# A change to a kernel

A Trainium2 kernel in raw Bass. Each change is traced through the code before it is run; then its result is given, and at the end why.

## The inputs

From the reference program:

~~~python
kernel_name = 'mk_metaformer_d2_conv_nhwc768_r4_f30307'
~~~

The reference program's inputs, by name, type and shape:

~~~text
x: float32 [4, 32, 32, 192]
L0_conv_qkv_w: float32 [576, 192]
L0_conv_qkv_b: float32 [576]
L0_conv_proj_w: float32 [192, 192]
L0_conv_proj_b: float32 [192]
L0_conv_rel_pos_h: float32 [63, 16]
L0_conv_rel_pos_w: float32 [63, 16]
L0_ffn_gate_w: float32 [8, 192]
L0_ffn_gate_bank: float32 [8, 192, 384]
L0_ffn_up_bank: float32 [8, 192, 384]
L0_ffn_down_bank: float32 [8, 384, 192]
L1_conv_qkv_w: float32 [576, 192]
L1_conv_qkv_b: float32 [576]
L1_conv_proj_w: float32 [192, 192]
L1_conv_proj_b: float32 [192]
L1_conv_rel_pos_h: float32 [63, 16]
L1_conv_rel_pos_w: float32 [63, 16]
L1_ffn_ln1_g: float32 [192]
L1_ffn_ln1_b: float32 [192]
L1_ffn_in_w: float32 [576, 192]
L1_ffn_in_b: float32 [576]
L1_ffn_out_w: float32 [192, 192]
L1_ffn_out_b: float32 [192]
L1_ffn_mlp_w1: float32 [192, 768]
L1_ffn_mlp_b1: float32 [768]
L1_ffn_mlp_w2: float32 [768, 192]
L1_ffn_mlp_b2: float32 [192]
L1_ffn_ln2_g: float32 [192]
L1_ffn_ln2_b: float32 [192]
L1_ffn_gate_w: float32 [4, 192]
L1_ffn_gate_b: float32 [4]
L1_ffn_exp_w1: float32 [4, 192, 768]
L1_ffn_exp_b1: float32 [4, 768]
L1_ffn_exp_w2: float32 [4, 768, 192]
L1_ffn_exp_b2: float32 [4, 192]
~~~

## The kernel

This version passes the check below. Parts that the changes do not touch are left out, as marked.

~~~python
from contextlib import ExitStack
import numpy as np
import concourse.bass as bass
from concourse import mybir
F32 = mybir.dt.float32
F16 = mybir.dt.float16
U32 = mybir.dt.uint32
ALU = mybir.AluOpType
ACT = mybir.ActivationFunctionType
AX = mybir.AxisListType
B, SIDE, C, NH, HD = 4, 32, 192, 12, 16
L = SIDE * SIDE
T = B * L
P = 128
TILES = T // P
CHUNK = 512
C0, C1 = P, C - P
GROUPS = 3
GH = NH // GROUPS
GW = GH * HD
KT = L // P
# ... lines 22 to 29 stand in the diff
R_LOW = 97
R_END = R_LOW + HD
QUARTERS = 4
def ts(i, n):
    return bass.ts(i, n)
class Pool:
    def __init__(self, nc, name):
        self.nc, self.name, self.stack, self.sems = nc, name, ExitStack(), []
    def __enter__(self):
        return self
    def __exit__(self, *what):
        if what[0] is None:
            nc, sems = self.nc, self.sems
            with nc.Block() as block:
                @block.sync
                def _(sp):
                    for s in sems:
                        sp.sem_clear(s)
        self.stack.close()
    def sb(self, name, width, dt=F32, parts=P):
        return self.stack.enter_context(self.nc.sbuf_tensor(f"{self.name}_{name}", [parts, width], dt))
    def ps(self, name, width=CHUNK):
        return self.stack.enter_context(self.nc.psum_tensor(f"{self.name}_{name}", [P, width], F32))
    def sem(self, name):
        s = self.stack.enter_context(self.nc.semaphore(f"{self.name}_{name}"))
        self.sems.append(s)
        return s
def linker(engine, sem):
    count = [0]
# ... lines 59 to 63 left out
def layer_norm(nc, name, src, eps, stats, turned_to, ident, gain=None, shift=None, parts=None, inner=None, direct=False):
    with Pool(nc, name) as m:
        mean, mdiff, vsum, var, std, rstd = (m.sb(n, TILES) for n in ("mean", "mdiff", "vsum", "var", "std", "rstd"))
        s_stats, s_chain, s_std = m.sem("stats"), m.sem("chain"), m.sem("std")
        s_norm, s_turned, s_evac = m.sem("norm"), m.sem("turned"), m.sem("evac")
        s_stored = m.sem("stored")
# ... lines 70 to 79 left out
                def moments(turn):
                    link(dve.tensor_tensor(mean[:, :], half[:, 1, :], half[:, 4, :], ALU.add))
                    link(dve.tensor_tensor(mdiff[:, :], half[:, 1, :], half[:, 4, :], ALU.subtract))
                    link(dve.tensor_tensor(vsum[:, :], half[:, 2, :], half[:, 5, :], ALU.add))
                    link(dve.tensor_tensor(mdiff[:, :], mdiff[:, :], mdiff[:, :], ALU.mult))
                    link(dve.tensor_scalar(vsum[:, :], vsum[:, :], 1.0 / C, eps, ALU.mult, ALU.add))
                    link(dve.scalar_tensor_tensor(out=var[:, :], in0=mdiff[:, :], scalar=0.25, in1=vsum[:, :],
                                                  op0=ALU.mult, op1=ALU.add))
                    link(dve.tensor_scalar(mean[:, :], mean[:, :], 0.5, None, ALU.mult))
                    dve.wait_ge(s_std, turn + 1)
                    link(dve.reciprocal(rstd[:, :], std[:, :]))
                    link(dve.tensor_tensor(std[:, :], rstd[:, :], rstd[:, :], ALU.mult))
                    link(dve.tensor_tensor(std[:, :], std[:, :], var[:, :], ALU.mult))
                    link(dve.tensor_scalar(std[:, :], std[:, :], -0.5, 1.5, ALU.mult, ALU.add))
                    link(dve.tensor_tensor(rstd[:, :], rstd[:, :], std[:, :], ALU.mult))
# ... lines 95 to 201 left out
def qkv(nc, name, parts, vt, w, scratch):
    rel = "rel_h" in w
# ... lines 204 to 207 left out
    with Pool(nc, name) as m:
# ... lines 209 to 211 left out
        bqk, bias, bv = m.sb("bqk", GROUPS), m.sb("bias", GROUPS), m.sb("bv", C)
        scale, gain = m.sb("scale", 1), m.sb("gain", 1)
# ... lines 214 to 218 left out
        s_w, s_b, s_tab, s_init, s_tabs = m.sem("w"), m.sem("b"), m.sem("tab"), m.sem("init"), m.sem("tabs")
        s_wh, s_wl, s_bias = m.sem("wh"), m.sem("wl"), m.sem("bias")
        s_qk, s_qt, s_hi, s_lo, s_st = m.sem("qk"), m.sem("qt"), m.sem("hi"), m.sem("lo"), m.sem("st")
        s_v, s_vt = m.sem("v"), m.sem("vt")
        s_rel, s_rhi, s_rlo = m.sem("rel"), m.sem("rhi"), m.sem("rlo")
# ... lines 224 to 235 left out
        with nc.Block() as block:
# ... lines 237 to 277 left out
            def _(pool):
                pool.memset(scale[0:GW, :], float(HD) ** -0.5).then_inc(s_init, 1)
                pool.memset(scale[GW:P, :], 1.0).then_inc(s_init, 1)
# ... lines 281 to 377 left out
            def _(act):
# ... lines 379 to 382 left out
                for c in range(CHUNKS):
                    for g in range(GROUPS):
# ... lines 385 to 390 left out
                        for buf, rows in ((queries, slice(0, GW)), (keys, slice(GW, P))):
                            act.activation(buf[rows, at(c, g)], qp[n % 2][rows, :], ACT.Identity,
                                           bias=bias[rows, g:g + 1], scale=gain[rows, 0:1]).then_inc(s_hi, 1)
# ... lines 394 to 400 left out
                for g in range(GROUPS):
                    for k in range(2):
                        if g:
                            act.wait_ge(s_rst[k], g * 256)
                        for qq in range(8):
                            n = g * 16 + 8 * k + qq
                            act.wait_ge(s_rel, n + 1)
                            src, out, _ = rel_views(rp[qq % 4], rhi[k], rhi[k], k, qq)
                            act.activation(out, src, ACT.Identity).then_inc(s_rhi, 1)
# ... lines 410 to 413 left out
def row_bank(bank, k, j):
    if k == 0:
        return bank[:, :].rearrange("p (b s j x) -> p j b s x", b=B, s=2, j=4)[:, j]
    return bank[:, j * P:(j + 1) * P].rearrange("p (n y) -> p n y", y=QSIDE)
def rel_views(bank, part, high, k, qq):
    half, first = qq // 4, qq % 4 * 4
    if k == 0:
        src = bank[:, :].rearrange("p (b s m) -> p b s m", b=B, s=2)
        where = [t[:, :].rearrange("p (b u s m) -> p u b s m", b=B, u=2, s=2)[
            :, half, :, :, first * QSIDE:(first + 4) * QSIDE] for t in (part, high)]
    else:
        src = bank[:, :].rearrange("p (j n y) -> p n y j", j=4, y=QSIDE)
# ... lines 426 to 432 stand in the diff
        ka = [m.sb(f"ka{u}", 2 * L, F16) for u in range(RING)]
        halves = 2 if rel else 1
        RANK = 64 if rel else HD
        qm = [m.sb(f"qm{u}", halves * L, F16) for u in range(RING)]
        km = [m.sb(f"km{u}", L, F16) for u in range(RING)]
        vs = [m.sb(f"vs{u}", 2 * KT * 32) for u in range(RING)]
        osb = [m.sb(f"o{u}", CHUNK) for u in range(RING)]
        pr = [[m.sb(f"p{h}{k}", L) for k in range(2)] for h in range(2)]
# ... lines 441 to 448 stand in the diff
        s_ones = m.sem("ones")
        s_ld = [m.sem(f"ld{u}") for u in range(RING)]
        s_lm = [m.sem(f"lm{u}") for u in range(RING)]
        s_vs, s_mm, s_mx = m.sem("vs"), m.sem("maxprod"), m.sem("maxima")
        s_chain = m.sem("chain")
        s_m16, s_row, s_qm = m.sem("m16"), m.sem("maxrow"), m.sem("qamax")
        s_s, s_e, s_pv = m.sem("scores"), m.sem("exp"), m.sem("pv")
        s_o, s_at = m.sem("out"), [m.sem(f"maxplaced{k}") for k in range(2)]
        s_st = [m.sem(f"st{u}") for u in range(RING)]
# ... lines 458 to 462 left out
        def queries(h, version, first, count):
            at = (h * versions + version) * L + first
            return slice(at, at + count)
        def load(sp, pair, u):
            heads = bass.ds(pair * 2, 2)
            for part, row in ((0, R_QK), (1, R_QK + HD), (0, R_LOW)):
                sp.dma_start(ka[u][row:row + HD, :].rearrange("p (h n) -> p h n", h=2),
                             scratch["qk"][1, heads, part, :, :].rearrange("h r n -> r h n")).then_inc(s_ld[u], 16)
            if not rel:
                for part, row in ((0, R_QK), (0, R_QK + HD), (1, R_LOW)):
                    sp.dma_start(qa[u][row:row + HD, :].rearrange("p (h n) -> p h n", h=2),
                                 scratch["qk"][0, heads, part, :, :].rearrange("h r n -> r h n")
                                 ).then_inc(s_ld[u], 16)
                return
            for h in range(2):
# ... lines 478 to 483 left out
                for k in range(2):
                    for half in range(2):
                        row = R_REL + 2 * QSIDE * k
# ... lines 487 to 489 left out
                        sp.dma_start(dst, src.broadcast_to([2 * QSIDE, 2, L])).then_inc(s_ld[u], 16)
        def load_maxima(sp, pair, u):
            for h in range(2):
                head = bass.ds(pair * 2 + h, 1)
                base = 64 * h
                sp.dma_start(km[u][base:base + HD, :],
                             scratch["qk"][1, head, 0, :, :].rearrange("a r n -> (a r) n")).then_inc(s_lm[u], 16)
                src = scratch["qk"][0, head, 0, :, :].rearrange("a r n -> (a r) n").unsqueeze(1)
                sp.dma_start(qm[u][base:base + HD, :].rearrange("p (v n) -> p v n", v=halves),
                             src.broadcast_to([HD, halves, L])).then_inc(s_lm[u], 16)
# ... lines 500 to 504 left out
                for half in range(2):
                    row = base + (2 + half) * HD
                    src = scratch["rel"][head, 1, half, 0].rearrange("a r n -> (a r) n").unsqueeze(1)
                    sp.dma_start(qm[u][row:row + QSIDE, :].rearrange("p (v n) -> p v n", v=halves),
                                 src.broadcast_to([QSIDE, halves, L])).then_inc(s_lm[u], 16)
        def place_rows(sp, pair, u):
            sp.wait_ge(s_qm, pair + 1)
            for v in range(versions):
                for h in range(2):
# ... lines 514 to 526 stand in the diff
        def free(item, pair):
            if item[1] == "row":
                return s_qm, pair + (item[0] + 1)
            return s_mx, (pair + item[0]) * MAXES + (item[1] + 1)
        def use_bank(pe, pair, pos, item, u, skip=()):
            started = pair is None
            g = pos if started else len(START) + len(USES) * u + pos
            if item[1] == "row":
# ... lines 535 to 545 left out
            bank, q = mps[g % 3], 0 if started else pair
            v = (u + item[0]) % RING
            if item[1] == "row":
                pe.wait_ge(s_m16, q + (item[0] + 1))
                ins = pe.matmul(bank[0:2 * KT, 0:P], m16[:, :], ident16, start=True, stop=True)
                ins.then_inc(s_row, 1)
            else:
                n = item[1]
                h, qi, c = n % 2, n // 4, n // 2 % 2
                rows = slice(64 * h, 64 * h + RANK)
                q0 = (c if rel else 0) * L + qi * P
                ins = pe.matmul(bank[:, :], qm[v][rows, q0:q0 + P], km[v][rows, c * CHUNK:(c + 1) * CHUNK],
                                start=True, stop=True)
                ins.then_inc(s_mm, 1)
        def score(pe, pair, u, h, kt, first=False):
            if kt == 0:
                pe.wait_ge(s_at[0], (pair + 1) * 32)
            if not first:
                pe.wait_ge(s_e, pair * 16 + (2 * kt + h - 1))
            version = kt * P // Q if rel else 0
            if rel and kt == Q // P:
                pe.wait_ge(s_at[1], (pair + 1) * (32 * (versions - 1)))
            kcol = slice(h * L + kt * P, h * L + (kt + 1) * P)
            for c in range(2):
                ins = pe.matmul(sps[h][:, c * CHUNK:(c + 1) * CHUNK], ka[u][0:R_END, kcol],
                                qa[u][0:R_END, queries(h, version, c * CHUNK, CHUNK)], start=True, stop=True)
            ins.then_inc(s_s, 1)
        def weigh(pe, pair, u, kt):
            pe.wait_ge(s_e, pair * 16 + (2 * kt + 2))
            if kt == 0:
                pe.wait_ge(s_vs, pair * 2 + 2)
                pe.wait_ge(s_o, pair + 1)
            for h in range(2):
                for c in range(2):
                    row = 32 * (2 * h + c)
                    ins = pe.matmul(ops[row:row + 32, :], vs[u][:, (h * KT + kt) * 32:(h * KT + kt + 1) * 32],
                                    pr[h][kt % 2][:, c * CHUNK:(c + 1) * CHUNK], start=kt == 0, stop=kt == KT - 1)
            ins.then_inc(s_pv, 1)
        def pe_pair(pe, turn, pair, u, skip=()):
            pos = 0
            def maxima(steps):
                nonlocal pos
                for item in steps:
                    if item[0] not in skip:
                        if item == (2, 0):
# ... lines 591 to 613 stand in the diff
            dve.wait_ge(s_mm, pair * MAXES + (n + 1))
            dve.tensor_reduce(mx[:, n:n + 1], bank[:, :], AX.X, ALU.max).then_inc(s_mx, 1)
            if n < MAXES - 1:
                return
            dve.wait_ge(s_mx, pair * MAXES + MAXES)
# ... lines 619 to 622 left out
            dve.tensor_scalar(m16[:, :], m32[:, :], -1.0, None, ALU.mult).then_inc(s_m16, 1)
        def act_row(act, pair, u, bank):
            act.wait_ge(s_row, pair + 1)
            act.activation(mrow[u][:, :], bank[0:2 * KT, 0:P], ACT.Copy).then_inc(s_qm, 1)
        def dve_pair(dve, pair, u, skip=()):
            for item in USES:
                if item[0] not in skip and item[1] != "row":
                    dve_max(dve, pair + item[0], item[1], bank_of(u, item))
        def stage_values(pool, pair, u):
            src = vt[:, ts(pair, KT * 2 * HD)].rearrange("p (k f) -> p k f", k=KT)
# ... lines 633 to 643 stand in the diff
                    load_maxima(sp, u, u)
                    for h in range(2 if rel else 0):
                        sp.dma_start(ka[u][R_REL:R_QK, h * L:(h + 1) * L], hot).then_inc(s_ld[u], 16)
                    load(sp, u, u)
                def refill(it, u, last):
# ... lines 649 to 654 left out
                load_maxima(sp, RING, 0)
                place_rows(sp, 1, 1)
                with sp.Fori(1, LAST) as it:
                    for u in range(RING):
                        refill(it, u, False)
# ... lines 660 to 679 stand in the diff
                pe.wait_ge(s_lm[0], 16 * MAX_LOADS + CONST)
                for pos, item in enumerate(START):
                    if item == (1, 0):
                        pe.wait_ge(s_lm[1], 16 * MAX_LOADS + CONST)
                    use_bank(pe, None, pos, item, 0)
                pe.wait_ge(s_ld[0], 16 * LOADS + CONST)
                score(pe, 0, 0, 0, 0, first=True)
                score(pe, 0, 0, 1, 0, first=True)
                with pe.Fori(0, LAST) as it:
                    for u in range(RING):
# ... lines 690 to 695 stand in the diff
                    ones = vs[u][:, :].rearrange("p (k f) -> p k f", f=32)
                    dve.memset(ones[:, :, HD:32], 1.0).then_inc(s_ones, 1)
                    dve.memset(ka[u][R_MAX:R_MAX + 1, :], 1.0).then_inc(s_ones, 1)
                    if not rel:
                        for buf in (qa, ka):
                            dve.memset(buf[u][R_REL:R_QK, :], 0.0).then_inc(s_ones, 1)
# ... lines 702 to 717 stand in the diff
                    act.wait_ge(s_s, pair * 16 + (2 * kt + h + 1))
                    if kt >= 2:
                        act.wait_ge(s_pv, pair * KT + (kt - 1))
                    act.activation(pr[h][kt % 2][:, :], sps[h][:, :], ACT.Exp).then_inc(s_e, 1)
                def sums(turn, pair, u):
                    act.wait_ge(s_pv, pair * KT + KT)
                    act.wait_ge(s_st[u], (turn + 1) * 16)
                    act.activation(osb[u][:, :], ops[:, :], ACT.Copy).then_inc(s_o, 1)
                def store(pair, u):
                    act.wait_ge(s_o, pair + 2)
# ... lines 728 to 744 stand in the diff
                with act.Fori(1, LAST) as it:
                    for u in range(RING):
                        act_pair(it, it * RING + u, u)
                for u in range(RING):
# ... lines 749 to 843 stand in the diff
        self.xt, self.w, self.experts, self.bias, self.b2 = xt, w, experts, bias, b2
        self.iota = iota.unsqueeze(1).broadcast_to([P, 4, E8])
        self.gw = [m.sb("gw0", 32), m.sb("gw1", 32, parts=C1)]
        self.gb = m.sb("gb", experts) if bias is not None else None
        self.b2s = m.sb("b2", experts * C) if b2 is not None else None
        self.logits, self.value, self.comb, self.scaled = (
            m.sb(n, TILES * E8) for n in ("logits", "value", "comb", "scaled"))
        self.one = m.sb("one", TILES)
# ... lines 852 to 855 left out
        self.s_gw, self.s_pad, self.s_begin = m.sem("gw"), m.sem("gwpad"), m.sem("begin")
        self.s_l, self.s_copy, self.s_turned = m.sem("logit"), m.sem("lcopy"), m.sem("lturned")
        self.s_read, self.s_exp, self.s_chain = m.sem("gread"), m.sem("gexp"), m.sem("gchain")
        self.loads = 2 + (bias is not None) + (b2 is not None)
        self.count = (4 if bias is None else 2) + 10 + 5 + (3 if bias is None else 2) + 2
# ... lines 861 to 916 left out
    def exp(self, act):
        act.wait_ge(self.s_begin, 2 + (self.experts < E8))
        act.activation(self.value[:, :], self.value[:, :], ACT.Exp).then_inc(self.s_exp, 1)
    def steps(self, dve, chunk, res):
        done = [0]
# ... lines 922 to 977 left out
W_SCALE = 64.0
def feed_forward(nc, name, parts, room, res, blocks, mt, w_up, w_down, ident, gate_bank=None, b_up=None, gate=None,
                 b_down=None, stats=None, final=None):
# ... lines 981 to 1009 left out
        s_down, s_y, s_bias = m.sem("down"), m.sem("y"), m.sem("bias")
# ... lines 1011 to 1052 left out
            def _(pool):
                if gates:
                    gates.clear(pool)
# ... lines 1056 to 1251 left out
def turn(nc, name, src, parts, ident):
    xa_hi, xa_lo, xb = parts
    with Pool(nc, name) as m:
# ... lines 1255 to 1257 left out
        with nc.Block() as block:
            @block.tensor
            def _(pe):
                for n in range(TILES // 4):
                    if n >= 2:
                        pe.wait_ge(s_lo, 2 * n - 2)
                    for j in range(4):
                        t = 4 * n + j
                        pe.transpose(t0[n % 2][:, j * P:(j + 1) * P], src[:, t * C:t * C + C0], ident)
                        ins = pe.transpose(t1[n % 2][0:C1, j * P:(j + 1) * P], src[:, t * C + C0:(t + 1) * C], ident)
                    ins.then_inc(s_t, 1)
            @block.scalar
            def _(act):
                for n in range(TILES // 4):
                    act.wait_ge(s_t, n + 1)
                    cols = slice(n * CHUNK, (n + 1) * CHUNK)
                    act.activation(xa_hi[:, cols], t0[n % 2][:, :], ACT.Identity).then_inc(s_hi, 1)
                    act.activation(xb[0:C1, cols], t1[n % 2][0:C1, :], ACT.Identity).then_inc(s_hi, 1)
            @block.vector
            def _(dve):
                for n in range(TILES // 4):
                    cols = slice(n * CHUNK, (n + 1) * CHUNK)
                    dve.wait_ge(s_hi, 2 * n + 2)
                    dve.tensor_tensor(xa_lo[:, cols], t0[n % 2][:, :], xa_hi[:, cols], ALU.subtract).then_inc(s_lo, 1)
                    dve.tensor_tensor(xb[C1:P, cols], t1[n % 2][0:C1, :], xb[0:C1, cols],
                                      ALU.subtract).then_inc(s_lo, 1)
def build(nc, a, out, stop=99):
    with ExitStack() as ctx:
        def sb(name, width, dt=F32, parts=P):
            return ctx.enter_context(nc.sbuf_tensor(name, [parts, width], dt))
        x = sb("x", TILES * C)
        y = sb("y", TILES * C)
        vt = sb("vt", TILES * C)
        xt = [sb("xt0", T), sb("xt1", T)]
        ident, ident16 = sb("ident", P), sb("ident16", P, F16)
        iota, cols = sb("iota", 8), sb("cols", 8)
        stats = sb("stats", TILES * 6)
        scratch = {
            "qk": nc.dram_tensor("qk_parts", [2, B * NH, 2, HD, L], F16, kind="Internal").ap(),
            "rel": nc.dram_tensor("rel_parts", [B * NH, 2, 2, 2, QSIDE, L], F16, kind="Internal").ap(),
# ... lines 1298 to 1303 stand in the diff
            with nc.Block() as block:
                @block.vector
                def _(dve):
                    for n in range(4):
                        dve.wait_ge(s_x[n], 16)
                        for t in range(8 * n, 8 * n + 8):
                            dve.bn_stats(stats[:, ts(t, 6)], x[:, ts(t, C)]).then_inc(s_bn, 1)
                @block.sync
                def _(sp):
                    for n in range(4):
                        sp.dma_start(x[:, n * 8 * C:(n + 1) * 8 * C].rearrange("p (t f) -> p t f", t=8),
                                     a["x"][n * 8 * P:(n + 1) * 8 * P, :].rearrange("(t p) f -> p t f", p=P)
                                     ).then_inc(s_x[n], 16)
                    sp.dma_start(ident[:, :], a["ident"]).then_inc(s_in, 16)
                    sp.dma_start(ident16[:, :], a["ident16"]).then_inc(s_in, 16)
                    sp.dma_start(iota[:, :], a["iota"].broadcast_to([P, 8])).then_inc(s_in, 16)
                    for k, key in enumerate(("ln1_g", "ln1_b", "ln2_g", "ln2_b")):
                        sp.dma_start(cols[:, 2 * k:2 * k + 1], a[key][0:C0, :]).then_inc(s_in, 16)
                        sp.dma_start(cols[0:C1, 2 * k + 1:2 * k + 2], a[key][C0:C, :]).then_inc(s_in, 16)
                    sp.wait_ge(s_in, 11 * 16)
        idn = ident[:, :]
        def thirds(tile):
            wide = tile[:, :].bitcast(F16)
            return [wide[:, T * k:T * (k + 1)] for k in range(3)]
        parts = thirds(vt)
        hidden = [t[:, :].bitcast(F16) for t in xt]
        room = [t[:, 0:T].bitcast(F16) for t in (xt[0], xt[1], y)]
        stages = []
        def conv(l):
            w = {k: a[f"{l}_{k}"] for k in ("wqk", "bqk", "wv", "bv", "rel_h", "rel_w")}
# ... lines 1334 to 1342 stand in the diff
                                           gate=dict(xt=xt, w=a["f0_gate"], experts=8, iota=iota[:, :]),
                                           stats=stats))
        conv("c1")
        w1 = {k: a[f"f1_{k}"] for k in ("wqk", "bqk", "wv", "bv")}
        def hidden_qkv():
            with nc.sbuf_tensor("f1_parts", [P, TILES * C], F32) as wide:
                layer_norm(nc, "h", y, 1e-5, stats, xt, idn, gain=cols[:, 0:2], shift=cols[:, 2:4],
# ... lines 1350 to 1357 stand in the diff
                                         parts=parts))
        stages.append(lambda: feed_forward(nc, "moe", parts, hidden, y, 4, 6, a["exp_w1"], a["exp_w2"], idn, b_up=a["exp_b1"],
                                           gate=dict(xt=xt, w=a["f1_gate"], experts=4, iota=iota[:, :], bias=a["f1_gate_b"],
                                                     b2=a["exp_b2"]), final=(x, out)))
        for s in stages[:stop]:
            s()
def _attn(inputs, l, qkv_w, qkv_b, proj_w, proj_b):
    w, bias = np.asarray(inputs[qkv_w]), np.asarray(inputs[qkv_b])
    q, k, v = w[0:C], w[C:2 * C], w[2 * C:]
    bq, bk = bias[0:C], bias[C:2 * C]
    groups = [slice(GW * g, GW * (g + 1)) for g in range(GROUPS)]
# ... lines 1369 to 1404 left out
    row, column = (np.equal.outer(np.arange(QSIDE), t) for t in (token % Q // QSIDE, token % QSIDE))
# ... lines 1406 to 1421 left out
~~~

## The check

Each version is built for the chip and then run in the instruction-level simulator with its race detector on. The run must end, and the outputs must be finite and agree with the reference within bounds. A version can fail by a data race, a semaphore race, a deadlock, NaN or inf, wrong values, a read of memory that it has not written, or a refusal by the build. The simulator fills memory that was never written with NaN and refuses most reads of bytes that still belong to an earlier tile.

## Change 1, to the kernel above

~~~diff
--- before.py
+++ after.py
@@ -22,8 +22,8 @@
 QSIDE = SIDE // 2
 Q = QSIDE * QSIDE
 PAIRS = B * NH // 2
-EARLY_HEADS = (B - 1) * NH
 RING = 3
+HALF, HALVES = C // 2, 2 * B
 R_REL = 0
 R_QK = 64
 R_MAX = 96
@@ -426,7 +426,8 @@
         where = [t[:, :].rearrange("p (n s y x) -> p s n y x", s=2, y=QSIDE, x=QSIDE)[
             :, half, :, :, first:first + 4] for t in (part, high)]
     return src, where[0], where[1]
-def attention(nc, name, vt, rel, scratch, hot, ident16, room=None, spots=None):
+def attention(nc, name, vt, rel, scratch, hot, ident16, by_pool, res, wo, bo, stats=None, room=None, spots=None, spare=None,
+              ctx=None):
     with Pool(nc, name) as m:
         versions = QUARTERS if rel else 1
         qa = room or [m.sb(f"qa{u}", 2 * L, F16) for u in range(RING)]
@@ -441,8 +442,23 @@
         mx = m.sb("mx", 2 * KT * 2)
         m32, m16 = m.sb("m32", 2 * KT), m.sb("m16", 2 * KT, F16)
         mrow = [m.sb(f"mrow{u}", P, F16, parts=2 * KT) for u in range(RING)]
-        z, rz = m.sb("z", CHUNK), m.sb("rz", CHUNK)
-        s_z, s_rz, s_rzst = m.sem("z"), m.sem("rz"), m.sem("rzst")
+        z, rz = m.sb("z", 64, parts=HALF), m.sb("rz", 64, parts=HALF)
+        num, inv = ([spare[0:HALF, k * L:(k + 1) * L] for k in range(2)] if spare is not None else
+                    [m.sb(f"t{k}", L, parts=HALF)[:, :] for k in range(2)])
+        xh, xl = ctx or [m.sb(f"x{k}", HALVES * L, F16, parts=HALF)[:, :] for k in range(2)]
+        pw = m.sb("pw", 2 * C, parts=HALF)
+        pwh, pwl = (m.sb(n, 2 * C, F16, parts=HALF) for n in ("pwh", "pwl"))
+        bias = m.sb("bias", C)
+        s_rz = m.sem("rz")
+        by_sync = {k: m.sem(f"{k}sync") for k in ("z", "rzst", "numinv")}
+        past = by_pool["past"]
+        by_pool["past"] += HALVES - 1
+        s_mul, s_xh, s_x = m.sem("mul"), m.sem("xh"), m.sem("x")
+        s_mul7, s_xh7, s_x7 = ([m.sem(f"{n}{c}") for c in range(2)] for n in ("mullast", "xhlast", "xlast"))
+        s_pw, s_pwh, s_pwl, s_bias = m.sem("pw"), m.sem("pwh"), m.sem("pwl"), m.sem("bias")
+        s_y, s_add, s_bn = m.sem("y"), m.sem("add"), m.sem("bn")
+        heads = scratch["o"].rearrange("a (h c r) n -> (a h) c r n", h=2, c=2)
+        zheads = scratch["rz"].rearrange("(h c) n -> h (c n)", c=2)
         sps = [m.ps(f"s{h}", L) for h in range(2)]
         mps = [m.ps(f"m{k}") for k in range(3)]
         ops = m.ps("o")
@@ -514,13 +530,12 @@
                     sp.dma_start(qa[u][R_MAX:R_MAX + 1, queries(h, v, 0, L)],
                                  mrow[u][h * KT:(h + 1) * KT, :]).then_inc(s_at[v > 0], 16)
         EARLY = 14
-        counts = [(2, 0, 0, 0)] + (KT - 2) * [(0, 2, 2, 0)] + [(0, 2, 2, 2)]
         ROWS = 5
         items, PLAN = [(1, n) for n in range(EARLY, MAXES)] + [(2, n) for n in range(EARLY)], []
-        for kt in range(KT):
-            PLAN.append([[items.pop(0) for _ in range(c)] for c in counts[kt]])
-            if kt == ROWS:
-                PLAN[kt][2] += [(1, "row")]
+        for step in range(1, KT + 1):
+            PLAN.append([[items.pop(0) for _ in range(2)] for _ in range(2)])
+            if step == ROWS:
+                PLAN[-1][1] += [(1, "row")]
         assert not items
         USES = [item for steps in PLAN for step in steps for item in step]
         START = [(0, n) for n in range(MAXES)] + [(0, "row")] + [(1, n) for n in range(EARLY)]
@@ -591,23 +606,17 @@
                             pe.wait_ge(s_lm[(u + 2) % RING], (turn + (u + 2) // RING + 1) * (16 * MAX_LOADS) + CONST)
                         use_bank(pe, pair, pos, item, u, skip)
                     pos += 1
-            for kt in range(KT):
-                if kt:
-                    score(pe, pair, u, 0, kt)
-                maxima(PLAN[kt][0])
-                if kt:
-                    score(pe, pair, u, 1, kt)
-                maxima(PLAN[kt][1])
-                if kt:
-                    weigh(pe, pair, u, kt - 1)
-                if kt == KT - 1 and 1 not in skip:
+            for step in range(1, KT + 1):
+                if step < KT:
+                    for h in range(2):
+                        score(pe, pair, u, h, step)
+                elif 1 not in skip:
                     pe.wait_ge(s_ld[(u + 1) % RING], (turn + (u + 1) // RING + 1) * (16 * LOADS) + CONST)
-                    score(pe, pair + 1, (u + 1) % RING, 0, 0)
-                maxima(PLAN[kt][2])
-            weigh(pe, pair, u, KT - 1)
-            if 1 not in skip:
-                score(pe, pair + 1, (u + 1) % RING, 1, 0)
-            maxima(PLAN[KT - 1][3])
+                    for h in range(2):
+                        score(pe, pair + 1, (u + 1) % RING, h, 0)
+                maxima(PLAN[step - 1][0])
+                weigh(pe, pair, u, step - 1)
+                maxima(PLAN[step - 1][1])
         def bank_of(u, item):
             return mps[(len(START) + len(USES) * u + USES.index(item)) % 3]
         def dve_max(dve, pair, n, bank):
@@ -633,11 +642,78 @@
             for h in range(2):
                 dst = vs[u][:, h * KT * 32:(h + 1) * KT * 32].rearrange("p (k f) -> p k f", k=KT)
                 pool.tensor_copy(dst[:, :, 0:HD], src[:, :, h * HD:(h + 1) * HD]).then_inc(s_vs, 1)
+        def sums_of(i):
+            return row_sums(scratch)[bass.ds(i * (4 * RING), 4 * RING), :].rearrange("r (q n) -> r q n", n=64)
+        def load_sums(queue, i, s):
+            queue.dma_start(z[:, :], sums_of(i)).then_inc(s["z"], 16)
+            for c in range(2):
+                queue.dma_start(num[:, c * CHUNK:(c + 1) * CHUNK], heads[bass.ds(i * (2 * RING), 2 * RING), c, 0:HD, :]
+                                ).then_inc(s["numinv"], 16)
+        def load_inverses(queue, i, done, s, stored):
+            queue.wait_ge(s_rz, done)
+            queue.dma_start(scratch["rz"][bass.ds(i * (4 * RING), 4 * RING), :].rearrange("r (q n) -> r q n", n=64),
+                            rz[:, :]).then_inc(s["rzst"], 16)
+            queue.wait_ge(s["rzst"], stored * 16)
+            queue.dma_start(inv, zheads[bass.ds(i * (2 * RING), 2 * RING), :].unsqueeze(1).broadcast_to(
+                [2 * RING, HD, L])).then_inc(s["numinv"], 16)
+        def invert(dve, s, done):
+            dve.wait_ge(s["z"], done * 16)
+            dve.reciprocal(rz[:, :], z[:, :]).then_inc(s_rz, 1)
+        def project(pe):
+            pe.wait_ge(s_pwl, 1)
+            pe.wait_ge(s_e, PAIRS * 16)
+            for i in range(TILES // 2):
+                b = i // (KT // 2)
+                if i % (KT // 2) == 0 and b < B - 1:
+                    pe.wait_ge(s_x, 2 * b + 2)
+                elif b == B - 1 and i % 2 == 0:
+                    pe.wait_ge(s_x, HALVES - 1)
+                    pe.wait_ge(s_x7[i % (KT // 2) // 2], 1)
+                if i >= 4:
+                    pe.wait_ge(s_add, i - 3)
+                bank = yp[i % 4]
+                for t in range(2 * i, 2 * i + 2):
+                    out = bank[:, t % 2 * C:(t % 2 + 1) * C]
+                    for j in range(2):
+                        at = slice((2 * b + j) * L + t % KT * P, (2 * b + j) * L + (t % KT + 1) * P)
+                        w = slice(j * C, (j + 1) * C)
+                        pe.matmul(out, xh[:, at], pwh[:, w], start=j == 0, stop=False)
+                        pe.matmul(out, xh[:, at], pwl[:, w], start=False, stop=False)
+                        ins = pe.matmul(out, xl[:, at], pwh[:, w], start=False, stop=j == 1)
+                ins.then_inc(s_y, 1)
+        def add(dve, i):
+            dve.wait_ge(s_y, i + 1)
+            if i % 2 == 0:
+                dve.wait_ge(s_bias, i // 2 + 1)
+            cols = slice(2 * i * C, 2 * (i + 1) * C)
+            dve.scalar_tensor_tensor(out=res[:, cols], in0=yp[i % 4][:, 0:2 * C], scalar=1.0 / W_SCALE,
+                                     in1=res[:, cols], op0=ALU.mult, op1=ALU.add).then_inc(s_add, 1)
+            if i:
+                moments(dve, i - 1)
+        def moments(dve, i):
+            if stats is None:
+                return
+            dve.wait_ge(s_add, i + 1)
+            for t in range(2 * i, 2 * i + 2):
+                dve.bn_stats(stats[:, ts(t, 6)], res[:, ts(t, C)]).then_inc(s_bn, 1)
+        def scale_last(engine, c):
+            cols = slice(c * CHUNK, (c + 1) * CHUNK)
+            engine.wait_ge(by_sync["numinv"], 48)
+            engine.tensor_tensor(num[:, cols], num[:, cols], inv[:, cols], ALU.mult).then_inc(s_mul7[c], 1)
+        def low_last(engine, c):
+            cols, at = slice(c * CHUNK, (c + 1) * CHUNK), slice((HALVES - 1) * L + c * CHUNK,
+                                                                (HALVES - 1) * L + (c + 1) * CHUNK)
+            engine.wait_ge(s_xh7[c], 1)
+            engine.tensor_tensor(xl[:, at], num[:, cols], xh[:, at], ALU.subtract).then_inc(s_x7[c], 1)
+        yp = [sps[k // 2][:, k % 2 * CHUNK:(k % 2 + 1) * CHUNK] for k in range(4)]
         LAST = PAIRS // RING - 1
         LATE = [()] * (RING - 2) + [(2,), (1, 2)]
         with nc.Block() as block:
             @block.sync
             def _(sp):
+                for j in range(2):
+                    sp.dma_start(pw[:, j * C:(j + 1) * C], wo[j * HALF:(j + 1) * HALF, :]).then_inc(s_pw, 16)
+                sp.dma_start(bias[:, :], bo.broadcast_to([P, C])).then_inc(s_pw, 16)
                 for u in range(RING):
                     for h in range(2 if rel else 0):
                         sp.dma_start(km[u][64 * h + HD:64 * h + 64, :], spots).then_inc(s_lm[u], 16)
@@ -660,20 +736,37 @@
                 for u in range(RING):
                     refill(LAST, u, u == RING - 1)
                 place_rows(sp, PAIRS - 1, RING - 1)
+                sp.wait_ge(s_x, HALVES - 1)
                 for u in range(RING):
-                    sp.wait_ge(s_st[u], 16 * (EARLY_HEADS // 2 // RING + 1))
-                sp.dma_start(z[0:2 * EARLY_HEADS, :], row_sums(scratch)[0:2 * EARLY_HEADS, :]).then_inc(s_z, 16)
-                sp.wait_ge(s_rz, 1)
-                sp.dma_start(scratch["rz"][0:2 * EARLY_HEADS, :], rz[0:2 * EARLY_HEADS, :]).then_inc(s_rzst, 16)
-                sp.wait_ge(s_rzst, 16)
+                    sp.wait_ge(s_st[u], 16 * (PAIRS // RING + 1))
+                load_sums(sp, HALVES - 1, by_sync)
+                load_inverses(sp, HALVES - 1, HALVES, by_sync, 1)
             @block.gpsimd
             def _(pool):
                 for u in range(RING):
                     stage_values(pool, u, u)
+                pool.wait_ge(s_pw, 3 * 16)
+                for n in range(TILES // 4):
+                    tiles = res[:, 4 * n * C:4 * (n + 1) * C].rearrange("p (t f) -> p t f", t=4)
+                    pool.tensor_tensor(tiles, tiles, bias[:, :].unsqueeze(1).broadcast_to([P, 4, C]),
+                                       ALU.add).then_inc(s_bias, 1)
                 with pool.Fori(1, PAIRS // RING) as it:
                     for u in range(RING):
                         pool.wait_ge(s_pv, it * (KT * RING) + KT * (u + 1 - RING))
                         stage_values(pool, it * RING + u, u)
+                    for u in range(RING):
+                        pool.wait_ge(s_st[u], it * 16 + 16)
+                    load_sums(pool, it - 1, by_pool)
+                    load_inverses(pool, it - 1, it, by_pool, it + past)
+                    pool.wait_ge(by_pool["numinv"], it * 48 + past * 48)
+                    pool.tensor_tensor(num, num, inv, ALU.mult).then_inc(s_mul, 1)
+                    pool.wait_ge(s_mul, it)
+                    pool.tensor_copy(xh[:, ts(it - 1, L)], num).then_inc(s_xh, 1)
+                    pool.wait_ge(s_xh, it)
+                    pool.tensor_tensor(xl[:, ts(it - 1, L)], num, xh[:, ts(it - 1, L)], ALU.subtract).then_inc(s_x, 1)
+                    pool.wait_ge(s_x, it)
+                scale_last(pool, 1)
+                low_last(pool, 1)
             @block.tensor
             def _(pe):
                 pe.wait_ge(s_ones, ONES)
@@ -690,6 +783,7 @@
                         pe_pair(pe, it, it * RING + u, u)
                 for u in range(RING):
                     pe_pair(pe, LAST, LAST * RING + u, u, LATE[u])
+                project(pe)
             @block.vector
             def _(dve):
                 for u in range(RING):
@@ -702,16 +796,32 @@
                 for u in range(RING):
                     dve.sem_inc(s_st[u], 16)
                 dve.sem_inc(s_o, 1)
+                dve.wait_ge(s_pwh, 1)
+                dve.scalar_tensor_tensor(out=pwl[:, :], in0=pw[:, :], scalar=W_SCALE, in1=pwh[:, :],
+                                         op0=ALU.mult, op1=ALU.subtract).then_inc(s_pwl, 1)
                 for pos, item in enumerate(START):
                     if item[1] != "row":
                         dve_max(dve, item[0], item[1], mps[pos % 3])
-                with dve.Fori(0, LAST) as it:
+                for u in range(RING):
+                    dve_pair(dve, u, u)
+                with dve.Fori(1, LAST) as it:
                     for u in range(RING):
+                        if u == 1:
+                            invert(dve, by_pool, it + past)
                         dve_pair(dve, it * RING + u, u)
                 for u in range(RING):
+                    if u == 1:
+                        invert(dve, by_pool, LAST + past)
                     dve_pair(dve, LAST * RING + u, u, LATE[u])
-                dve.wait_ge(s_z, 16)
-                dve.reciprocal(rz[0:2 * EARLY_HEADS, :], z[0:2 * EARLY_HEADS, :]).then_inc(s_rz, 1)
+                for i in range(TILES // 2):
+                    if i == 4:
+                        invert(dve, by_sync, 1)
+                    if i == 8:
+                        scale_last(dve, 0)
+                        low_last(dve, 0)
+                    add(dve, i)
+                moments(dve, TILES // 2 - 1)
+                dve.wait_ge(s_add, TILES // 2)
             @block.scalar
             def _(act):
                 def exp(pair, kt, h):
@@ -728,17 +838,17 @@
                     act.dma_start(scratch["o"][bass.ds(pair, 1)].rearrange("a p n -> (a p) n"),
                                   osb[u][:, :]).then_inc(s_st[u], 16)
                 def act_pair(turn, pair, u, first=False, last=False):
-                    exp(pair, 0, 0)
-                    if not first:
-                        sums(turn - (u == 0), pair - 1, (u - 1) % RING)
                     for kt in range(KT):
-                        if kt:
-                            exp(pair, kt, 0)
-                        exp(pair, kt, 1)
+                        for h in range(2):
+                            exp(pair, kt, h)
+                        if kt == 0 and not first:
+                            sums(turn - (u == 0), pair - 1, (u - 1) % RING)
                         if kt == 1 and not first:
                             store(pair - 1, (u - 1) % RING)
                         if kt == ROWS and not last:
                             act_row(act, pair + 1, (u + 1) % RING, bank_of(u, (1, "row")))
+                act.wait_ge(s_pw, 3 * 16)
+                act.activation(pwh[:, :], pw[:, :], ACT.Identity, scale=W_SCALE).then_inc(s_pwh, 1)
                 act_row(act, 0, 0, mps[START.index((0, "row")) % 3])
                 for u in range(RING):
                     act_pair(0, u, u, first=u == 0)
@@ -749,95 +859,12 @@
                     act_pair(LAST, LAST * RING + u, u, last=u == RING - 1)
                 sums(LAST, PAIRS - 1, RING - 1)
                 store(PAIRS - 1, RING - 1)
-                for u in range(RING):
-                    act.wait_ge(s_st[u], 16 * (PAIRS // RING + 1))
+                for c in range(2):
+                    act.wait_ge(s_mul7[c], 1)
+                    act.activation(xh[:, (HALVES - 1) * L + c * CHUNK:(HALVES - 1) * L + (c + 1) * CHUNK],
+                                   num[:, c * CHUNK:(c + 1) * CHUNK], ACT.Copy).then_inc(s_xh7[c], 1)
 def row_sums(scratch):
     return scratch["o"].rearrange("a (s r) n -> (a s) r n", r=32)[:, HD, :]
-def project(nc, name, res, w, b, scratch, stats=None):
-    with Pool(nc, name) as m:
-        rows = 2 * (B * NH - EARLY_HEADS)
-        z, rz = m.sb("z", P), m.sb("rz", P)
-        pw = [m.sb("pw0", C), m.sb("pw1", C, parts=C1)]
-        bias = m.sb("bias", C)
-        groups = T // CHUNK
-        num = [[m.sb(f"num{k}{n}", CHUNK, parts=(C0, C1)[k]) for k in range(2)] for n in range(groups)]
-        inv = [[m.sb(f"inv{k}{n}", CHUNK, parts=(C0, C1)[k]) for k in range(2)] for n in range(groups)]
-        yp = [m.ps(f"y{u}") for u in range(4)]
-        s_w, s_z, s_rz, s_rzst = m.sem("w"), m.sem("z"), m.sem("rz"), m.sem("rzst")
-        s_ld = [m.sem(f"ld{n}") for n in range(groups)]
-        s_at, s_y, s_add, s_bias, s_bn = (m.sem(n) for n in ("at", "y", "add", "bias", "bn"))
-        heads = scratch["o"].rearrange("a (h c r) n -> (a h) c r n", h=2, c=2)
-        zheads = scratch["rz"].rearrange("(h c) n -> h c n", c=2)
-        with nc.Block() as block:
-            @block.sync
-            def _(sp):
-                sp.dma_start(z[0:4 * rows, :], row_sums(scratch)[2 * EARLY_HEADS:, :].rearrange(
-                    "r (q n) -> r q n", n=P)).then_inc(s_z, 16)
-                sp.dma_start(pw[0][:, :], w[0:C0, :]).then_inc(s_w, 16)
-                sp.dma_start(pw[1][:, :], w[C0:C, :]).then_inc(s_w, 16)
-                sp.dma_start(bias[:, :], b.broadcast_to([P, C])).then_inc(s_w, 16)
-                for n in range(groups):
-                    if n == EARLY_HEADS // NH * 2:
-                        sp.wait_ge(s_rz, 1)
-                        sp.dma_start(scratch["rz"][2 * EARLY_HEADS:, :].rearrange("r (q n) -> r q n", n=P),
-                                     rz[0:4 * rows, :]).then_inc(s_rzst, 16)
-                        sp.wait_ge(s_rzst, 16)
-                    for k, (h0, hs) in enumerate(((0, 8), (8, 4))):
-                        at = slice(n // 2 * NH + h0, n // 2 * NH + h0 + hs)
-                        sp.dma_start(num[n][k][:, :], heads[at, n % 2, 0:HD, :]).then_inc(s_ld[n], 16)
-                        sp.dma_start(inv[n][k][:, :],
-                                     zheads[at, n % 2, :].unsqueeze(1).broadcast_to([hs, HD, CHUNK])
-                                     ).then_inc(s_ld[n], 16)
-            @block.gpsimd
-            def _(pool):
-                pool.wait_ge(s_w, 3 * 16)
-                for n in range(groups):
-                    tiles = res[:, 4 * n * C:4 * (n + 1) * C].rearrange("p (t f) -> p t f", t=4)
-                    pool.tensor_tensor(tiles, tiles, bias[:, :].unsqueeze(1).broadcast_to([P, 4, C]),
-                                       ALU.add).then_inc(s_bias, 1)
-                    pool.wait_ge(s_bias, n + 1)
-            @block.vector
-            def _(dve):
-                def scale(n):
-                    dve.wait_ge(s_ld[n], 64)
-                    for k in range(2):
-                        dve.tensor_tensor(num[n][k][:, :], num[n][k][:, :], inv[n][k][:, :],
-                                          ALU.mult).then_inc(s_at, 1)
-                def moments(n):
-                    if stats is None:
-                        return
-                    dve.wait_ge(s_add, 2 * n + 2)
-                    for t in range(4 * n, 4 * n + 4):
-                        dve.bn_stats(stats[:, ts(t, 6)], res[:, ts(t, C)]).then_inc(s_bn, 1)
-                dve.wait_ge(s_z, 16)
-                dve.reciprocal(rz[0:4 * rows, :], z[0:4 * rows, :]).then_inc(s_rz, 1)
-                for n in range(groups):
-                    if n == 0:
-                        scale(0)
-                    if n + 1 < groups:
-                        scale(n + 1)
-                    dve.wait_ge(s_bias, n + 1)
-                    for i in range(2 * n, 2 * n + 2):
-                        dve.wait_ge(s_y, i + 1)
-                        pair = res[:, 2 * i * C:2 * (i + 1) * C]
-                        dve.tensor_tensor(pair, pair, yp[i % 4][:, 0:2 * C], ALU.add).then_inc(s_add, 1)
-                    if n:
-                        moments(n - 1)
-                moments(groups - 1)
-            @block.tensor
-            def _(pe):
-                pe.wait_ge(s_w, 3 * 16)
-                for n in range(groups):
-                    pe.wait_ge(s_at, 2 * n + 2)
-                    for i in range(2 * n, 2 * n + 2):
-                        if i >= 4:
-                            pe.wait_ge(s_add, i - 3)
-                        for t in range(2 * i, 2 * i + 2):
-                            for k in range(2):
-                                ins = pe.matmul(yp[i % 4][:, t % 2 * C:(t % 2 + 1) * C],
-                                                num[n][k][:, t % 4 * P:(t % 4 + 1) * P], pw[k][:, :],
-                                                start=k == 0, stop=k == 1)
-                        ins.then_inc(s_y, 1)
 E8 = 8
 class Gates:
     def __init__(self, m, xt, w, experts, iota, bias=None, b2=None):
@@ -1298,6 +1325,7 @@
             "o": nc.dram_tensor("o_sums", [B * NH // 2, P, CHUNK], F32, kind="Internal").ap(),
             "rz": nc.dram_tensor("rz_rows", [2 * B * NH, CHUNK], F32, kind="Internal").ap(),
         }
+        by_pool = {"past": 0} | {k: ctx.enter_context(nc.semaphore(f"{k}_by_pool")) for k in ("z", "rzst", "numinv")}
         with Pool(nc, "start") as m:
             s_in, s_bn = m.sem("in"), m.sem("bn")
             s_x = [m.sem(f"x{n}") for n in range(4)]
@@ -1334,9 +1362,8 @@
             w["own"] = a["own"]
             stages.append(lambda: layer_norm(nc, l + "ln", x, 1e-6, stats, xt, idn, parts=thirds(y), direct=True))
             stages.append(lambda: qkv(nc, l + "qkv", thirds(y), vt, w, scratch))
-            stages.append(lambda: attention(nc, l + "att", vt, True, scratch, a["hot"], ident16[:, :], room,
-                                            a["spots"]))
-            stages.append(lambda: project(nc, l + "proj", x, a[f"{l}_wo"], a[f"{l}_bo"], scratch, stats))
+            stages.append(lambda: attention(nc, l + "att", vt, True, scratch, a["hot"], ident16[:, :], by_pool, x, a[f"{l}_wo"],
+                                            a[f"{l}_bo"], stats, room, a["spots"], spare=y[:, T:T + 2 * L]))
         conv("c0")
         stages.append(lambda: layer_norm(nc, "f0ln", x, 1e-5, stats, xt, idn, parts=parts))
         stages.append(lambda: feed_forward(nc, "f0", parts, hidden, x, 8, 3, a["f0_up"], a["f0_down"], idn, gate_bank=a["f0_bank"],
@@ -1350,8 +1377,8 @@
                            parts=thirds(wide), inner=x)
                 qkv(nc, "f1qkv", thirds(wide), vt, w1, scratch)
         stages.append(hidden_qkv)
-        stages.append(lambda: attention(nc, "f1att", vt, False, scratch, None, ident16[:, :]))
-        stages.append(lambda: project(nc, "f1proj", y, a["f1_wo"], a["f1_bo"], scratch))
+        stages.append(lambda: attention(nc, "f1att", vt, False, scratch, None, ident16[:, :], by_pool, y, a["f1_wo"], a["f1_bo"],
+                                        ctx=[t[0:HALF, :] for t in hidden]))
         stages.append(lambda: turn(nc, "f1turn", y, parts, idn))
         stages.append(lambda: feed_forward(nc, "mlp", parts, hidden, y, 1, 6, a["mlp_w1"], a["mlp_w2"], idn, b_up=a["mlp_b1"], b_down=a["mlp_b2"], stats=stats))
         stages.append(lambda: layer_norm(nc, "xm", y, 1e-5, stats, xt, idn, gain=cols[:, 4:6], shift=cols[:, 6:8],
~~~

### Trace

1. The diff in order:
- Constants: `EARLY_HEADS` goes; `HALF, HALVES` = 96, 8 come.
- `attention` signature gains `by_pool, res, wo, bo, stats, spare, ctx`.
- Buffers: `z`, `rz` become [96,64]; `num`, `inv` [96,1024]; `xh`, `xl` [96,8192] F16; `pw`, `pwh`, `pwl`, `bias`; new semaphores.
- `PLAN`: four maxima per step over eight steps, with the row at step 5.
- `pe_pair`: both scores of a step, then maxima, `weigh`, maxima.
- Helpers for sums, inversion and projection; `yp` aliases the four banks of `sps`.
- sync, gpsimd, tensor, vector and scalar streams gain normalisation and projection.
- The separate `project` block goes; `build` adds three long-lived semaphores and the calls.

2. Space. Persistent tensors: x, y, vt 3 × 24576 = 73728; xt 32768; ident, ident16, iota, cols, stats 1600; total 108096 bytes per partition. A rel attention has ka 12288, qm 12288, km 6144, vs 6144, osb 6144, pr 16384, maxima buffers 992, z and rz 512, xh and xl 32768, pw/pwh/pwl/bias 3840: 97504. The sum is 205600 bytes. The Trainium skill's SBUF page leaves about 208 KiB usable, so about 7,200 bytes remain. The f1 attention adds own qa (12288) and num/inv (8192) but takes xh, xl from `hidden`; its sum is about 187168. PSUM is 4 + 3 + 1 banks, as `yp` allocates nothing.

3. Aliases. `spare=y[:, T:T+2*L]` is columns 4096 to 6143 of 6144, while `room` takes y only to column 4095. No overlap. The rel residual is x, untouched otherwise in that stage. In f1 the residual is y and `ctx` is xt viewed as F16, 8192 wide = 8 × 1024. `qkv` receives `thirds(wide)`, not xt, and later stages receive xt after the attention ends. No live data is overwritten in the printed calls.

4. Geometry. One `it` covers 3 pairs, 12 sum rows; 12 × 8 pieces of 64 fill 96 partitions of `z`. `heads[...6 heads, c, 0:HD, :]` fills 96 × 512 of `num`; `zheads` gives 6 heads × 1024, broadcast over 16. Half 2b+j is batch b, channels 96j to 96j+95, which matches `wo[j * HALF:...]`. Tile t of batch b = i//4 reads columns (2b+j)·1024 + (t%8)·128. Every operand starts at partition 0. Weights carry 64 and `add` multiplies by 1/64. The omitted product is only low × low.

5. Can `pr` be overwritten too early, now that next-pair scores precede `weigh(7)`? `exp(pair+1,0,h)` writes `pr[h][0]`, last read by `weigh(6)`, issued in step 7 before those scores. The TensorE page states that matmuls complete in program order, so the `s_s` increment covers it. `exp(pair+1,1,h)` writes `pr[h][1]`, read by `weigh(7)`; it now follows `sums`, whose `act.wait_ge(s_pv, pair * KT + KT)` covers all eight weighs. For kt ≥ 2 the wait for `kt - 1` covers weigh(kt−2). Closed.

6. Can the new PE order lock? Step k scores wait for exps of k−1; those wait at most for weigh(k−3), issued in step k−2. At step 8 next scores need exp 7, which needs weigh(5), issued in step 6. `weigh(pair,0)` waits `s_o >= pair+1`; `sums(pair-1)` runs after the two first exps, which depend only on already issued scores. No cycle.

7. Maxima: 18 items of (1,·) plus 14 of (2,·) equal 32 = 8 × 4. (1,31) is index 17, in step 5's first list; (2,0), (2,1), then row at index 20. The row therefore follows all its maxima. Its bank returns at index 23, step 6's second list, after weigh(5); `act_row` follows exp(5) and needs only the step 5 row. START has 47 and USES 33 entries, so rotation remains 2 + pos mod 3. The bank-wait body at 535-545 is left out; `free`, derived from items, is printed. The `refill` body is also left out; printed placements show no new dependency through it.

8. Pool loop. it runs 1..7. `s_st` starts at 16; three stored slots after turn it−1 read 16·(it+1), the value waited. Per trip z gains 16, rzst 16, numinv 3 × 16 = 48. First call past = 0: waits 16, 16, 48; trip 4: 64, 64, 192; last: 112, 112, 336. The second call begins with past = 7, so trip 1 waits 128, 128, 384. No increment is missing. These semaphores are not in any Pool's clear list, consistent with `past`.

9. Is DVE's `invert` in turn it, before `dve_pair` of u=1, deadlocked with pool? Pool needs the store of pair 3it−1, issued by ACT at kt=1 of pair 3it. PE and ACT reach that while DVE serves u=0. Pool has staged values 3it..3it+2 before that wait, so `s_vs` is met. The invert releases pool, which finishes before staging 3it+3. There are six loop inverts plus one for `LAST`: seven, with `s_rz` 7. Closed.

10. Buffer reuse: `num` is reloaded only after `pool.wait_ge(s_x, it)`; `inv` reads end by `s_mul`; `rz` is rewritten only after a new `z`, issued after the rzst wait. The inverse read waits for rzst, as the DMA page requires. Pool-to-Pool steps carry semaphore waits, heeding the GPSIMD warning about cores. Values and indices match.

11. The eighth half. sp waits `s_x` 7 and all `s_st` at 144, then loads num and z. DVE inverts at i=4, reaching `s_rz` 8; sp stores and loads inv, numinv 48. DVE scales chunk 0 at i=8, pool scales chunk 1, ACT copies each after `s_mul7[c]`, subtraction waits `s_xh7[c]`. Does DVE block on PE here? Adds 0 to 7 use halves 0 to 3 only. PE waits for `s_x7[0]` at i=12 and `s_x7[1]` at i=14; columns 0-511 are tiles 24-27, i=12,13. All met.

12. Projection banks. `pe.wait_ge(s_e, PAIRS * 16)` = 384 ends every exp read of `sps`. yp slot reuse waits `s_add >= i-3`, so add i−4 has read it. At i=4 the wait is 1; at 15 it is 12. Two groups in one bank are sequential: the first finishes before the second's `start`, so the PSUM page's bit clearing loses nothing. `add` waits `s_y`, and on even i `s_bias` i//2+1, covering tiles 4n..4n+3. `bn_stats` waits `s_add`. Last trip: `moments(15)` waits 16.

13. Start-up: sp issues three loads on `s_pw`; ACT, pool wait 48; DVE waits `s_pwh`; PE waits `s_pwl`. GpSimd touches only SBUF. ACT's dropped final `s_st` waits are taken over by sp's 144.

14. Weighing: no fault remains in the printed lines. The riskiest access is the write of `pr[h][1]` against the delayed `weigh(7)`, closed by the `s_pv` wait in `sums` before kt=1. Residual doubt lies in the left-out bank and refill waits, and in the margin of about 7,200 bytes. The forecast is a pass.

Verdict before the run: it passes the check (chance of passing: 84 in 100).

### Result

The version passed the check. It also gave the right result on a Trainium2 chip.

## Why change 1 passed

A near version failed with a semaphore race:

~~~text
SemaphoreRace: Pool (I-14596) drains, which waits for semaphore $100 z_by_pool to reach 224, the software DGE's count for the DMAs it queued on it, but the semaphore is at 112 after being decremented or cleared without a dma_reset: on hardware Pool is still waiting (dma_reset the semaphore before clearing it).
~~~

From that version to this one:

~~~diff
--- before.py
+++ after.py
@@ -451,6 +451,7 @@
         bias = m.sb("bias", C)
         s_rz = m.sem("rz")
-        by_sync = {k: m.sem(f"{k}sync") for k in by_pool}
-        m.sems += by_pool.values()
+        by_sync = {k: m.sem(f"{k}sync") for k in ("z", "rzst", "numinv")}
+        past = by_pool["past"]
+        by_pool["past"] += HALVES - 1
         s_mul, s_xh, s_x = m.sem("mul"), m.sem("xh"), m.sem("x")
         s_mul7, s_xh7, s_x7 = ([m.sem(f"{n}{c}") for c in range(2)] for n in ("mullast", "xhlast", "xlast"))
@@ -757,6 +758,6 @@
                         pool.wait_ge(s_st[u], it * 16 + 16)
                     load_sums(pool, it - 1, by_pool)
-                    load_inverses(pool, it - 1, it, by_pool, it)
-                    pool.wait_ge(by_pool["numinv"], it * 48)
+                    load_inverses(pool, it - 1, it, by_pool, it + past)
+                    pool.wait_ge(by_pool["numinv"], it * 48 + past * 48)
                     pool.tensor_tensor(num, num, inv, ALU.mult).then_inc(s_mul, 1)
                     pool.wait_ge(s_mul, it)
@@ -807,9 +808,9 @@
                     for u in range(RING):
                         if u == 1:
-                            invert(dve, by_pool, it)
+                            invert(dve, by_pool, it + past)
                         dve_pair(dve, it * RING + u, u)
                 for u in range(RING):
                     if u == 1:
-                        invert(dve, by_pool, LAST)
+                        invert(dve, by_pool, LAST + past)
                     dve_pair(dve, LAST * RING + u, u, LATE[u])
                 for i in range(TILES // 2):
@@ -1325,5 +1326,5 @@
             "rz": nc.dram_tensor("rz_rows", [2 * B * NH, CHUNK], F32, kind="Internal").ap(),
         }
-        by_pool = {k: ctx.enter_context(nc.semaphore(f"{k}_by_pool")) for k in ("z", "rzst", "numinv")}
+        by_pool = {"past": 0} | {k: ctx.enter_context(nc.semaphore(f"{k}_by_pool")) for k in ("z", "rzst", "numinv")}
         with Pool(nc, "start") as m:
             s_in, s_bn = m.sem("in"), m.sem("bn")
~~~

The easiest place to break was the reuse of the three software-DGE semaphores by three attention calls (`conv("c0")`, `conv("c1")`, `f1att`). Each call makes seven Pool trips, so `z` gains 7 × 16 = 112.

The near version had `m.sems += by_pool.values()`, so leaving the `Pool` ran `sp.sem_clear(s)` on semaphores that DMAs issued from gpsimd had incremented. The second call then brought `z_by_pool` to 112 again, while the software DGE's count of queued DMAs stood at 224. That is the message's pair of numbers, and it says Pool would still be waiting on hardware. The deciding rule comes from the message: such a semaphore may not be cleared without a `dma_reset` when later DMAs issued from gpsimd count on it again.

Here the semaphores come from `build`'s `ctx`, are in no `m.sems`, and keep counting. `past = by_pool["past"]` and `by_pool["past"] += HALVES - 1` give 0, 7 and 14, and the waits add it: `it + past`, `it * 48 + past * 48`, `LAST + past`. The second call's first trip therefore waits 128, 128 and 384. `s_rz` is per call, so its wait stays `it`. The `by_sync` semaphores, fed from the sync queue, are new in every call and may still be cleared by the `Pool`.

The trace in hindsight. The forecast was right. Step 8 decided it: 112, 112 and 336 after seven trips, then 128, 128 and 384, with "These semaphores are not in any Pool's clear list". It noticed the missing clear without giving the software DGE's count as the reason, and step 14 ranked the `pr[h][1]` write as riskiest instead. Step 7 rested partly on the left-out bank-wait and `refill` bodies. The pass settles, for the build and the simulator, the doubts of step 14 about those waits and the margin of about 7,200 bytes; the chip run gave the right result.

To carry over. When DMAs issued from gpsimd count on a semaphore that serves several phases, check that nothing clears it without a `dma_reset`, and, where it is not cleared and keeps counting, that every wait in later phases carries the earlier phases' total.
